# A change to a kernel

A Trainium2 kernel in raw Bass. Each change is traced through the code before it is run; then its result is given, and at the end why.

## The inputs

The reference program's inputs, by name, type and shape:

~~~text
x: float32 [8, 512, 512]
ctx_2048: float32 [8, 64, 512]
mask_BxS2_ik0: int32 [8, 64]
g_xattn: float32 [1]
g_ffn: float32 [1]
L0_xattn_Wq: float32 [512, 512]
L0_xattn_bq: float32 [512]
L0_xattn_Wk: float32 [512, 512]
L0_xattn_bk: float32 [512]
L0_xattn_Wv: float32 [512, 512]
L0_xattn_bv: float32 [512]
L0_xattn_Wo: float32 [512, 512]
L0_xattn_bo: float32 [512]
L0_xattn_ln_gamma: float32 [512]
L0_xattn_ln_beta: float32 [512]
L0_xattn_residual_scale: float32 []
L0_ffn_gate_w: float32 [2048, 512]
L0_ffn_gate_b: float32 [2048]
L0_ffn_val_w: float32 [2048, 512]
L0_ffn_val_b: float32 [2048]
L0_ffn_out_w: float32 [512, 2048]
L0_ffn_out_b: float32 [512]
~~~

## The kernel

This version passes the check below. Parts that the changes do not touch are left out, as marked.

~~~python
import math
from contextlib import ExitStack
import concourse.bass as bass
from concourse import mybir
F32 = mybir.dt.float32
F16 = mybir.dt.float16
I32 = mybir.dt.int32
ALU = mybir.AluOpType
ACT = mybir.ActivationFunctionType
AX = mybir.AxisListType.X
P = 128
EPS = 1e-5
# ... lines 13 to 18 left out
HALF = 1536.0
# ... lines 20 to 25 left out
        self.sem, self.per = sem, per
    def count(self, row, n):
        return row * self.per + n
def build(nc, x, ctx_in, mask, g_x, g_f, Wq, bq, Wk, bk, Wv, bv, Wo, bo, ln_g, ln_b, res_scale,
          gate_w, gate_b, val_w, val_b, out_w, out_b, out):
    B, S, D = x.shape
    T = ctx_in.shape[1]
    F = gate_w.shape[0]
    NH = 16
    HD = D // NH
    KC = D // P
    FC = F // P
    NT = S // P
    CW = 512
    NCH = F // CW
    HPC = P // HD
    NPAIR = NH // 2
# ... lines 43 to 45 left out
    es = ExitStack()
    with es:
        es.enter_context(nc.allow_non_contiguous_dma(reason="small tables"))
        def sb(name, shape, dt=F32):
            return es.enter_context(nc.sbuf_tensor(name, shape, dt))
        def sem(name):
            return es.enter_context(nc.semaphore(name))
        def per_row(name, per):
            return Signal(sem(name), per)
# ... lines 55 to 70 left out
        def room(n, k=1):
            return arena[:, n * KC * D:(n + k) * KC * D]
        gs = room(0, 2).rearrange("p (t f) -> p t f", t=2)
        vs = room(2, 2).rearrange("p (t f) -> p t f", t=2)
        probs = room(4, 2).rearrange("p (j s) -> p j s", j=NPAIR)
        qT = room(6).rearrange("p (k s) -> p k s", k=KC)
# ... lines 77 to 79 left out
        cT_hi, cT_lo = high_low(7)
        hT_hi, hT_lo = high_low(8)
        resid = room(9).rearrange("p (t d) -> p t d", t=NT)
# ... lines 83 to 89 stand in the diff
        wq_hi, wq_lo, wo_hi, wo_lo = (sb(n, [P, KC, D], F16) for n in ("wq_hi", "wq_lo", "wo_hi", "wo_lo"))
        gate_bias = sb("gate_bias", [P, F])
        val_bias = sb("val_bias", [P, F])
        bo_b = sb("bo_b", [P, D])
        gamma_b = sb("gamma_b", [P, D])
# ... lines 95 to 102 stand in the diff
        xqT = sb("xqT", [P, 2, KC, P], F16)
        hidT = sb("hidT", [P, FC, P], F16)
        eye = sb("eye", [P, P])
        eye16 = sb("eye16", [P, P], F16)
        ones = sb("ones", [P, P])
        bq_c = sb("bq_c", [P, KC])
# ... lines 109 to 117 left out
        down_q = sb("down_q", [P, 1])
# ... lines 119 to 127 left out
        round_c = sb("round_c", [P, 2])
        minus_half = sb("minus_half", [P, 1])
        stats = sb("stats", [P, NT, 3, 6])
        mv = sb("mv", [P, NT, 3, 2])
        var_e = sb("var_e", [P, 3, NT])
        rstd = sb("rstd", [P, 3, NT])
# ... lines 134 to 140 left out
        hmax = sb("hmax", [P, NT, 2])
        hg = sb("hg", [P, NT])
# ... lines 143 to 152 stand in the diff
            return ap.bitcast(F16).rearrange("p (n two) -> p n two", two=2)[:, :, 0]
        s_tab = sem("tables_loaded")
# ... lines 155 to 157 left out
        s_zero = sem("blocks_zeroed")
# ... lines 159 to 173 left out
        s_met_sp, s_met_dve, s_met_pool = (sem(f"{e}_waits_met") for e in ("sync", "vector", "pool"))
# ... lines 175 to 179 left out
        mask_set = per_row("mask_set", 1)
        st1 = per_row("ln1_stats", NT)
        ag1 = per_row("ln1_mean_var", NT)
        ve1 = per_row("ln1_var_eps", NT)
        rs1 = per_row("ln1_rstd", NT)
        sh1 = per_row("ln1_shift", NT)
        h_ready = per_row("ln1_out", NT)
        h_tr = per_row("h_transposed", NT)
        hi_ready = per_row("hT_high_ready", NT)
        lo_ready = per_row("hT_low_ready", NT)
        q_done = per_row("q_product", KC)
        qT_ready = per_row("qT_ready", KC)
# ... lines 192 to 202 stand in the diff
        ln_ag = per_row("ln23_mean_var", 2 * NT)
# ... lines 204 to 207 left out
        x1_ready = per_row("x1_ready", NT)
# ... lines 209 to 213 left out
        xq_ready = per_row("x_rounded", NT)
        res_ready = per_row("resid_ready", NT)
        xq_tr = per_row("xq_transposed", NT)
        xqT_ready = per_row("xqT_ready", NT)
        g_done = per_row("gate_product", NT * NCH)
        v_done = per_row("val_product", NT * NCH)
        g_out = per_row("gate_copied", NT * NCH)
        v_out = per_row("val_copied", NT * NCH)
        silu_done = per_row("silu_done", NT * 2)
        hid_ready = per_row("hidden_ready", NT * 2)
        hm_ready = per_row("hidden_max", NT * 2)
        hg_ready = per_row("hidden_gamma", NT)
        hr_ready = per_row("hidden_gamma_inverse", NT)
        hs_ready = per_row("hidden_scales", NT)
        hq_ready = per_row("hidden_rounded", NT * 2)
        hid_tr = per_row("hidden_transposed", NT * 2)
        hidT_ready = per_row("hidT_ready", NT * 2)
        o_done = per_row("out_product", NT)
        y_ready = per_row("y_ready", NT)
        y_stored = [per_row(f"y_stored{t}", 16) for t in range(NT)]
        def wait(eng, signal, row, n):
            value = signal.count(row, n)
            if isinstance(value, int) and value <= 0:
                return
            eng.wait_ge(signal.sem, value)
        def wait_alone(eng, met, signal, row, n):
# ... lines 240 to 254 stand in the diff
            def bcast(ap, n):
                return ap.rearrange("(a n) -> a n", a=1).to_broadcast([P, n])
            sp.dma_start(blocks(ctx_raw), ctx_in.rearrange("b t d -> (b t) d")
# ... lines 258 to 277 left out
            sp.wait_ge(s_kv, 2)
            sp.dma_start(kT_dram.rearrange("p m b t -> p (m b t)"), kT_all).then_inc(s_kvd, 16)
            sp.dma_start(v_dram.rearrange("(r p) n -> p r n", p=P), blocks(v_all)).then_inc(s_kvd, 16)
            sp.wait_ge(s_wtr, W_GROUPS)
# ... lines 282 to 302 stand in the diff
                    if t >= 2 and att:
                        residual_x(a, t - 2)
                    if t == 0 and att:
                        wait_alone(sp, s_met_sp, sc_done, a - 1, NPAIR)
# ... lines 307 to 321 stand in the diff
            rows(sp, body)
            for t in range(NT):
                wait(sp, y_stored[t], B - 1, 16)
        @block.gpsimd
        def _(pool):
# ... lines 327 to 329 left out
            G.affine_select(out=eye[:], in_=eye[:], compare_op=ALU.not_equal, fill=1.0, base=0,
                            pattern=[[-1, P]], channel_multiplier=1).then_inc(s_eye, 1)
            pool.wait_ge(s_eye, 2)
            G.tensor_copy(eye16[:], eye[:]).then_inc(s_eye, 1)
# ... lines 334 to 339 stand in the diff
                                       bass.bass_isa.ReduceOp.max).then_inc(s_amax, 1)
            pool.wait_ge(s_const, 1)
            def update(row, t):
                wait(pool, xt_loaded[t % 2], row, 16 * (t // 2 + 1))
                G.tensor_tensor(xres[:, t % 2, :], xres[:, t % 2, :], beta_b[:], ALU.add).then_inc(xres_ready.sem, 1)
                for k in range(2):
# ... lines 346 to 370 stand in the diff
                    if ffn:
                        for h in range(2):
                            wait(pool, silu_done, b, 2 * t + h + 1)
                            wait(pool, v_out, b, NCH * t + 2 * h + 2)
# ... lines 375 to 391 stand in the diff
            A = nc.scalar
            act.wait_ge(s_tab, 16 * N_TABLES)
            A.activation(tanh_x[:], gates[:, 0:1], ACT.Tanh)
            A.activation(tanh_f[:], gates[:, 1:2], ACT.Tanh).then_inc(s_tanh, 1)
            for n, raw in enumerate((gate_raw, val_raw, out_raw)):
                act.wait_ge(s_wrec, n + 1)
                for c in range(W_CHUNKS):
# ... lines 399 to 423 stand in the diff
                    A.activation(xa[:, t % 2, :], xa[:, t % 2, :], ACT.Identity, scale=rstd[:, 0, t:t + 1],
                                 bias=shift1[:, t:t + 1]).then_inc(h_ready.sem, 1)
# ... lines 426 to 490 stand in the diff
            V = nc.vector
            step = [0]
            def then(ins):
                step[0] += 1
                ins.then_inc(s_step, 1)
# ... lines 496 to 506 stand in the diff
                then(V.tensor_scalar(one, src, -FMAX, -LIM, ALU.is_lt, ALU.mult))
                V.tensor_tensor(y, y, one, ALU.add)
                then(V.tensor_scalar(fin, src, 0.0, 0.0, ALU.mult, ALU.is_equal))
                then(V.copy_predicated(y, fin, src))
# ... lines 511 to 562 left out
            for n, raw in enumerate((gate_raw, val_raw, out_raw)):
# ... lines 564 to 573 left out
                for c in range(W_CHUNKS):
                    dve.wait_ge(s_wround, W_CHUNKS * n + c + 1)
                    cols = raw[:, c * F:(c + 1) * F]
                    V.tensor_scalar(cols, cols, ROUND + 1.0, ROUND - 1.0, ALU.min, ALU.max).then_inc(s_wclip, 1)
                if n == 0:
                    dve.wait_ge(s_kvd, 32)
                for g in range(W_GROUPS):
                    dve.wait_ge(s_wtr, W_GROUPS * n + g + 1)
# ... lines 582 to 618 stand in the diff
                    n = 2 * t + k + 1
                    V.bn_stats(stats[:, t, 1 + k, :], src).then_inc(ln_stat.sem, 1)
# ... lines 621 to 625 left out
                def delta_stats(row, t):
                    wait(dve, wo_done, row, t + 1)
                    V.scalar_tensor_tensor(out=delta[:], in0=psA[0][:], scalar=rs_down[:, 0:1], in1=bo_b[:],
                                           op0=ALU.mult, op1=ALU.add).then_inc(d_ready.sem, 1)
                    wait(dve, d_ready, row, t + 1)
                    mean_var(row, t, 0, delta[:])
                def new_x(row, t):
                    V.scalar_tensor_tensor(out=delta[:], in0=delta[:], scalar=mv[:, t, 1, 0:1], in1=gamma_b[:],
                                           op0=ALU.subtract, op1=ALU.mult).then_inc(sd_ready.sem, 1)
# ... lines 635 to 647 stand in the diff
                                    apply_absolute_value=True).then_inc(xm_ready.sem, 1)
# ... lines 649 to 659 left out
                def x_stats(t):
                    wait(dve, xa_loaded[t % 2], c, 16 * (t // 2 + 1))
                    V.bn_stats(stats[:, t, 0, :], xa[:, t % 2, :]).then_inc(st1.sem, 1)
                    wait_alone(dve, s_met_dve, st1, c, t + 1)
                    V.bn_aggr(mv[:, t, 0, :], stats[:, t, 0, :]).then_inc(ag1.sem, 1)
                    wait(dve, ag1, c, t + 1)
                    V.tensor_scalar(var_e[:, 0, t:t + 1], mv[:, t, 0, 1:2], EPS, None, ALU.add).then_inc(ve1.sem, 1)
                def x_shift(t):
                    wait(dve, rs1, c, t + 1)
                    V.scalar_tensor_tensor(out=shift1[:, t:t + 1], in0=mv[:, t, 0, 0:1], scalar=-1.0,
                                           in1=rstd[:, 0, t:t + 1], op0=ALU.mult, op1=ALU.mult).then_inc(sh1.sem, 1)
# ... lines 671 to 719 stand in the diff
            M = nc.tensor
# ... lines 721 to 751 left out
            for n, raw in enumerate((gate_raw, val_raw, out_raw)):
# ... lines 753 to 756 left out
                for g in range(W_GROUPS):
# ... lines 758 to 762 left out
                    for i in range(8):
                        if n < 2:
                            k, r = g // 2, 8 * (g % 2) + i
                            src = codes[:, r * D + k * P:r * D + (k + 1) * P]
                        else:
                            k, r = 2 * g + i // KC, i % KC
                            src = codes[:, r * F + k * P:r * F + (k + 1) * P]
# ... lines 770 to 776 stand in the diff
                    if i == 0:
                        wait(pe, xqT_ready, b, t + 1)
                    for ps, w, done, used in ((psG[i % 2], wg, g_done, g_out), (psV[i % 2], wv, v_done, v_out)):
                        if n > 2:
                            wait(pe, used, b, n - 2)
                        for k in range(KC):
# ... lines 783 to 811 stand in the diff
                    for n, (lhsT, rhs) in enumerate(pairs):
                        ins = M.matmul(ps[:], lhsT, rhs, start=(n == 0), stop=(n == len(pairs) - 1))
                    return ins
                def query(m):
                    if m == 0:
                        wait(pe, lo_ready, a, NT)
                    if m == 1:
                        wait(pe, d_ready, b, 2)
                    if m >= 2:
                        wait(pe, qT_ready, a, m - 1)
                    cols = slice(m * P, (m + 1) * P)
                    products(psA[(m + 1) % 2], [(w[:, k, cols], h[:, k, :]) for k in range(KC)
                                                for w, h in ((wq_hi, hT_hi), (wq_hi, hT_lo), (wq_lo, hT_hi))]
                             ).then_inc(q_done.sem, 1)
                def scores(j):
                    m, r = j // 2, (j % 2) * 2 * HD
                    if j == 0:
                        wait(pe, qT_ready, a, KC)
                        wait(pe, kv_loaded, a, 16 * 6)
                        if pre:
                            wait(pe, lo_ready, c, 1)
                    if j == 1:
                        wait(pe, d_ready, b, 3)
                    if j >= 2:
# ... lines 836 to 862 stand in the diff
                             ).then_inc(wo_done.sem, 1)
                def h_transpose(t):
                    wait(pe, h_ready, c, t + 1)
# ... lines 866 to 938 stand in the diff
W_GROUPS = 8
# ... lines 940 to 943 left out
def kernel(**inputs):
# ... lines 945 to 948 left out
    arrays, args = {}, []
    for name in _INS:
        a = np.atleast_1d(np.ascontiguousarray(inputs[name]))
        arrays[f"in_{name}"] = a
        args.append(nc.dram_tensor(f"in_{name}", a.shape, mybir.dt.from_np(a.dtype), kind="ExternalInput").ap())
# ... lines 954 to 957 left out
~~~

## The check

Each version is built for the chip and then run in the instruction-level simulator with its race detector on. The run must end, and the outputs must be finite and agree with the reference within bounds. A version can fail by a data race, a semaphore race, a deadlock, NaN or inf, wrong values, a read of memory that it has not written, or a refusal by the build. The simulator fills memory that was never written with NaN and refuses most reads of bytes that still belong to an earlier tile.

## Change 1, to the kernel above

~~~diff
--- before.py
+++ after.py
@@ -83,7 +83,7 @@
         xa = room(10)[:, 0:2 * D].rearrange("p (t d) -> p t d", t=2)
         xres = room(10)[:, 2 * D:].rearrange("p (t d) -> p t d", t=2)
         xq32 = room(11)[:, 0:2 * D].rearrange("p (t d) -> p t d", t=2)
-        den = room(11)[:, 2 * D:].rearrange("p (t d) -> p t d", t=2)
+        c_tok = room(11)[:, 2 * D:].rearrange("p (t d) -> p t d", t=2)
         gate_raw, val_raw, out_raw = room(0, 4), room(4, 4), room(0, 4)
         wq_raw, wo_raw = room(8), room(9)
         nan_a, nan_b = area(3), area(4)
@@ -95,8 +95,8 @@
         beta_b = sb("beta_b", [P, D])
         outb_b = sb("outb_b", [P, D])
         kcur = sb("kcur", [P, KC, 2 * T])
-        vcur = sb("vcur", [P, NPAIR, 2 * HD])
-        den_ones = sb("den_ones", [P, 2 * HD])
+        vcur = sb("vcur", [P, NPAIR, 2 * HD + 2])
+        den_inv = sb("den_inv", [P, NT, NH])
         delta = sb("delta", [P, D])
         x1 = sb("x1", [P, D])
         x1c = sb("x1c", [P, D])
@@ -143,10 +143,11 @@
         hr = sb("hr", [P, NT])
         hscale = sb("hscale", [P, NT])
         oscale = sb("oscale", [P, NT])
-        bank = [es.enter_context(nc.psum_tensor(f"bank{i}", [P, CW], F32)) for i in range(8)]
+        psum = es.enter_context(nc.psum_tensor("psum", [P, 8 * CW], F32))
+        bank = [psum[:, i * CW:(i + 1) * CW] for i in range(8)]
         psG, psV, psA = bank[0:2], bank[2:4], bank[4:6]
         psT, psO = bank[6], bank[7]
-        psPV = [(psA[0], psA[1]), (psV[0], psV[1])]
+        psPV = psum[:, 4 * CW:6 * CW].rearrange("p (j n) -> p j n", j=NPAIR)
         def half(b):
             return b[:, :].bitcast(F16)
         def low(ap):
@@ -192,11 +193,12 @@
         sc_done = per_row("scores_product", NPAIR)
         p_ready = per_row("exp_ready", NPAIR)
         p_clip = per_row("exp_bounded", NPAIR // 2)
-        pv_done = per_row("pv_product", KC)
-        den_ready = per_row("denominators_inverse", KC)
-        c_ready = per_row("attention_output", KC)
-        ch_ready = per_row("cT_high_ready", KC)
-        cl_ready = per_row("cT_low_ready", KC)
+        pv_done = per_row("pv_product", NT)
+        den_ready = per_row("denominators_inverse", NT)
+        c_ready = per_row("attention_output", NT)
+        c_tr = per_row("attention_output_transposed", NT)
+        ch_ready = per_row("cT_high_ready", NT)
+        cl_ready = per_row("cT_low_ready", NT)
         wo_done = per_row("wo_product", NT)
         d_ready = per_row("delta_ready", NT)
         ln_stat = per_row("ln23_stats", 2 * NT)
@@ -240,15 +242,17 @@
             wait(eng, signal, row, n)
             eng.sem_inc(met, 1)
         block = es.enter_context(nc.Block())
-        def before(row, t):
-            return (row, t) if t else (row - 1, NT)
+        def ahead(row, t, n):
+            return row + (t + n) // NT, (t + n) % NT
         def rows(eng, body):
-            body(-2, False, False, True)
-            body(-1, False, True, True)
-            with eng.Fori(0, B - 2) as b:
-                body(b, True, True, True)
-            body(B - 2, True, True, False)
-            body(B - 1, True, False, False)
+            body(-2, False, False, False, True)
+            body(-1, False, False, True, True)
+            body(0, False, True, True, True)
+            with eng.Fori(1, B - 2) as b:
+                body(b, True, True, True, True)
+            body(B - 2, True, True, True, False)
+            body(B - 1, True, True, False, False)
+            body(B, True, False, False, False)
         SETUP_BANKS = 6
         @block.sync
         def _(sp):
@@ -282,21 +286,17 @@
             sp.dma_start(out_raw.rearrange("p (r n) -> p r n", n=F),
                          out_w.rearrange("(r p) n -> p r n", p=P)).then_inc(s_wt[2], 16)
             sp.wait_ge(s_kvd, 32)
-            sp.wait_ge(s_zero, 1)
+            sp.wait_ge(s_zero, 3)
             def residual_x(row, t):
-                if t >= 2:
-                    wait_alone(sp, s_met_sp, x1_ready, row, t - 1)
-                else:
-                    wait_alone(sp, s_met_sp, x1_ready, row - 1, NT + t - 1)
+                last, u = ahead(row, t, -2)
+                wait_alone(sp, s_met_sp, x1_ready, last, u + 1)
                 sp.dma_start(xres[:, t % 2, :], x[row, t * P:(t + 1) * P, :]).then_inc(xt_loaded[t % 2].sem, 16)
-            def body(b, ffn, att, pre):
+            def body(b, prev, ffn, att, pre):
                 a, c = b + 1, b + 2
                 for t in range(NT):
                     if pre:
-                        if t >= 2:
-                            wait_alone(sp, s_met_sp, h_tr, c, t - 1)
-                        else:
-                            wait_alone(sp, s_met_sp, h_tr, c - 1, NT + t - 1)
+                        last, u = ahead(c, t, -2)
+                        wait_alone(sp, s_met_sp, h_tr, last, u + 1)
                         sp.dma_start(xa[:, t % 2, :], x[c, t * P:(t + 1) * P, :]).then_inc(xa_loaded[t % 2].sem, 16)
                     if t < 2 and ffn:
                         residual_x(b, t + 2)
@@ -307,15 +307,13 @@
                         for i in range(HPC):
                             sp.dma_start(kcur[HD * i:HD * (i + 1), :, (i % 2) * T:(i % 2 + 1) * T],
                                          kT_dram[HD * i:HD * (i + 1), :, a, :]).then_inc(kv_loaded.sem, 16)
-                        wait_alone(sp, s_met_sp, pv_done, a - 1, KC)
+                        wait_alone(sp, s_met_sp, pv_done, a - 1, NT)
                         for e in range(2):
                             src = v_dram.rearrange("(b t) (j e d) -> b t j e d", t=T, e=2, d=HD)
                             sp.dma_start(vcur[e * T:(e + 1) * T, :, e * HD:(e + 1) * HD],
                                          src[a, :, :, e, :]).then_inc(kv_loaded.sem, 16)
-                    if ffn and t:
-                        store(b, t - 1)
-                if ffn:
-                    store(b, NT - 1)
+                    if (t < 2 and prev) or (t >= 2 and ffn):
+                        store(*ahead(b, t, -2))
             def store(b, t):
                 wait_alone(sp, s_met_sp, y_ready, b, t + 1)
                 sp.dma_start(out[b, t * P:(t + 1) * P, :], resid[:, t, :]).then_inc(y_stored[t].sem, 16)
@@ -334,6 +332,10 @@
             G.memset(kcur[:], 0.0)
             G.memset(minus_half[:], -0.5)
             G.memset(vcur[:], 0.0).then_inc(s_zero, 1)
+            pool.wait_ge(s_zero, 1)
+            for e in range(2):
+                G.memset(vcur[e * T:(e + 1) * T, :, 2 * HD + e:2 * HD + e + 1], 1.0).then_inc(s_zero, 1)
+            pool.wait_ge(s_zero, 3)
             for n in range(3):
                 pool.wait_ge(s_amax1, n + 1)
                 G.partition_all_reduce(amax[:, n:n + 1], amax1[:, n:n + 1], P,
@@ -346,25 +348,23 @@
                     wait(pool, ln_ve, row, 2 * t + k + 1)
                     G.tensor_tensor(rstd[:, 1 + k, t:t + 1], var_e[:, 1 + k, t:t + 1], minus_half[:],
                                     ALU.pow).then_inc(ln_rs.sem, 1)
-                if t >= 2:
-                    wait_alone(pool, s_met_pool, xq_tr, row, t - 1)
-                else:
-                    wait_alone(pool, s_met_pool, xq_tr, row - 1, NT + t - 1)
+                last, u = ahead(row, t, -2)
+                wait_alone(pool, s_met_pool, xq_tr, last, u + 1)
                 wait_alone(pool, s_met_pool, xs_ready, row, t + 1)
                 G.tensor_scalar(xq32[:, t % 2, :], x1c[:], xscale[:, t:t + 1], ROUND, ALU.mult,
                                 ALU.add).then_inc(xq_ready.sem, 1)
                 wait(pool, y_stored[t], row - 1, 16)
                 G.tensor_tensor(resid[:, t, :], x1[:], outb_b[:], ALU.add).then_inc(res_ready.sem, 1)
-            def body(b, ffn, att, pre):
+            def body(b, prev, ffn, att, pre):
                 a, c = b + 1, b + 2
                 if att:
                     wait(pool, p_ready, a - 1, NPAIR)
                     G.tensor_copy(scur[:, 0:1], att_scale[:, bass.ds(a, 1)])
                     G.tensor_copy(scur[:, 1:2], att_bias[:, bass.ds(a, 1)]).then_inc(mask_set.sem, 1)
                 for t in range(NT):
-                    if ffn and t < NT - 1:
-                        update(b, t + 1)
-                    if pre and t < NT - 1:
+                    if (ffn and t < NT - 1) or (att and t == NT - 1):
+                        update(*ahead(b, t, 1))
+                    if pre:
                         wait(pool, ve1, c, t + 1)
                         G.tensor_tensor(rstd[:, 0, t:t + 1], var_e[:, 0, t:t + 1], minus_half[:],
                                         ALU.pow).then_inc(rs1.sem, 1)
@@ -375,17 +375,6 @@
                             cols = slice(h * F // 2, (h + 1) * F // 2)
                             G.tensor_tensor(vs[:, t % 2, cols], gs[:, t % 2, cols], vs[:, t % 2, cols],
                                             ALU.mult).then_inc(hid_ready.sem, 1)
-                    if att and t == NT - 1:
-                        for g in range(KC):
-                            wait(pool, ch_ready, a, g + 1)
-                            G.tensor_tensor(cT_lo[:, g, :], den[:, g % 2, :], cT_hi[:, g, :],
-                                            ALU.subtract).then_inc(cl_ready.sem, 1)
-                    if pre and t == NT - 1:
-                        wait(pool, ve1, c, t + 1)
-                        G.tensor_tensor(rstd[:, 0, t:t + 1], var_e[:, 0, t:t + 1], minus_half[:],
-                                        ALU.pow).then_inc(rs1.sem, 1)
-                    if att and t == NT - 1:
-                        update(a, 0)
             rows(pool, body)
         @block.scalar
         def _(act):
@@ -399,25 +388,23 @@
                     cols = raw[:, c * F:(c + 1) * F]
                     A.activation(cols, cols, ACT.Identity, scale=wrec[:, n:n + 1],
                                  bias=round_c[:, 0:1]).then_inc(s_wround, 1)
-            def body(b, ffn, att, pre):
+            def body(b, prev, ffn, att, pre):
                 a, c = b + 1, b + 2
-                def silu(t):
-                    for h in range(2):
-                        cols = slice(h * F // 2, (h + 1) * F // 2)
-                        wait(act, g_out, b, NCH * t + 2 * h + 2)
-                        A.activation(gs[:, t % 2, cols], gs[:, t % 2, cols],
-                                     ACT.Silu).then_inc(silu_done.sem, 1)
-                def quant(t):
-                    wait(act, hs_ready, b, t + 1)
+                def silu(t, h):
+                    cols = slice(h * F // 2, (h + 1) * F // 2)
+                    wait(act, g_out, b, NCH * t + 2 * h + 2)
+                    A.activation(gs[:, t % 2, cols], gs[:, t % 2, cols], ACT.Silu).then_inc(silu_done.sem, 1)
+                def quant(row, t):
+                    wait(act, hs_ready, row, t + 1)
                     for h in range(2):
                         cols = slice(h * F // 2, (h + 1) * F // 2)
                         A.activation(gs[:, t % 2, cols], vs[:, t % 2, cols], ACT.Identity,
                                      scale=hscale[:, t:t + 1], bias=round_c[:, 0:1]).then_inc(hq_ready.sem, 1)
-                def hidden_T(t):
-                    for h, src in enumerate((psT, psG[0])):
-                        wait(act, hid_tr, b, 2 * t + h + 1)
+                def hidden_T(row, t):
+                    for h in range(2):
+                        wait(act, hid_tr, row, 2 * t + h + 1)
                         A.activation(hidT[:, h * FC // 2:(h + 1) * FC // 2, :].rearrange("p k n -> p (k n)"),
-                                     half(src), ACT.Identity,
+                                     half(psO), ACT.Identity,
                                      bias=round_c[:, 1:2]).then_inc(hidT_ready.sem, 1)
                 def norm(t):
                     wait(act, sh1, c, t + 1)
@@ -426,65 +413,54 @@
                 def h_high(t):
                     wait(act, h_tr, c, t + 1)
                     A.copy(hT_hi[:, :, t * P:(t + 1) * P],
-                           psA[1][:, :].rearrange("p (k n) -> p k n", k=KC)).then_inc(hi_ready.sem, 1)
+                           psA[1].rearrange("p (k n) -> p k n", k=KC)).then_inc(hi_ready.sem, 1)
+                def query(m):
+                    wait(act, q_done, a, m + 1)
+                    A.activation(qT[:, m, :], psA[(m + 1) % 2][:], ACT.Identity, scale=down_q[:, 0:1],
+                                 bias=bq_c[:, m:m + 1]).then_inc(qT_ready.sem, 1)
                 def exps(js):
                     for j in js:
                         wait(act, sc_done, a, j + 1)
                         A.activation(probs[:, j, :], psA[(j + 1) % 2][:], ACT.Exp, scale=scur[:, 0:1],
                                      bias=scur[:, 1:2]).then_inc(p_ready.sem, 1)
-                def c_high(g):
-                    wait(act, c_ready, a, g + 1)
-                    if g == 0:
+                def c_high(t):
+                    wait(act, c_tr, a, t + 1)
+                    if t == 0:
                         wait(act, wo_done, b, NT)
-                    A.copy(cT_hi[:, g, :], den[:, g % 2, :]).then_inc(ch_ready.sem, 1)
-                if att:
-                    for m in range(KC):
-                        wait(act, q_done, a, m + 1)
-                        A.activation(qT[:, m, :], psA[(m + 1) % 2][:], ACT.Identity, scale=down_q[:, 0:1],
-                                     bias=bq_c[:, m:m + 1]).then_inc(qT_ready.sem, 1)
-                if ffn:
-                    silu(0)
-                if pre:
-                    norm(0)
-                    h_high(0)
-                if att:
-                    wait(act, mask_set, a, 1)
-                    exps(range(0, NPAIR // 2))
-                if ffn:
-                    quant(0)
-                if att:
-                    exps(range(NPAIR // 2, NPAIR))
-                if ffn:
-                    silu(1)
-                if pre:
-                    norm(1)
-                if ffn:
-                    hidden_T(0)
-                if pre:
-                    h_high(1)
-                if ffn:
-                    quant(1)
-                    silu(2)
-                if pre:
-                    norm(2)
-                if ffn:
-                    hidden_T(1)
-                if pre:
-                    h_high(2)
-                if ffn:
-                    quant(2)
-                    silu(3)
-                if att:
-                    for g in range(KC):
-                        c_high(g)
-                if ffn:
-                    hidden_T(2)
-                if pre:
-                    norm(3)
-                    h_high(3)
-                if ffn:
-                    quant(3)
-                    hidden_T(3)
+                    A.copy(cT_hi[:, :, t * P:(t + 1) * P],
+                           psT.rearrange("p (k n) -> p k n", k=KC)).then_inc(ch_ready.sem, 1)
+                for t in range(NT):
+                    if att and t == 0:
+                        for m in range(KC - 1):
+                            query(m)
+                    last = ahead(b, t, -1)
+                    down = prev if t == 0 else ffn
+                    if att and t == 1:
+                        wait(act, mask_set, a, 1)
+                        exps(range(0, NPAIR // 2))
+                    if down:
+                        quant(*last)
+                    if att and t == 0:
+                        query(KC - 1)
+                    if att and t == 1:
+                        exps(range(NPAIR // 2, NPAIR))
+                    if att and t == 2:
+                        c_high(0)
+                    if ffn:
+                        silu(t, 0)
+                    if att and t == 2:
+                        c_high(1)
+                    if down:
+                        hidden_T(*last)
+                    if att and t == 2:
+                        c_high(2)
+                    if ffn:
+                        silu(t, 1)
+                    if att and t == 2:
+                        c_high(3)
+                    if pre:
+                        norm(t)
+                        h_high(t)
             rows(act, body)
         @block.vector
         def _(dve):
@@ -496,11 +472,7 @@
                 dve.wait_ge(s_step, step[0])
             V.memset(ones[:], 1.0)
             V.memset(round_c[:, 0:1], ROUND)
-            V.memset(round_c[:, 1:2], -HALF)
-            V.memset(den_ones[0:T, HD:2 * HD], 0.0)
-            V.memset(den_ones[T:P, 0:HD], 0.0)
-            V.memset(den_ones[0:T, 0:HD], 1.0)
-            then(V.memset(den_ones[T:P, HD:2 * HD], 1.0))
+            then(V.memset(round_c[:, 1:2], -HALF))
             def clean(y, src, one, two):
                 fin = two.bitcast(I32)
                 V.tensor_scalar(y, src, FMAX, LIM, ALU.is_gt, ALU.mult)
@@ -582,37 +554,40 @@
                     src = half(bank[g % SETUP_BANKS])
                     V.tensor_scalar(ternary[:, (n * W_GROUPS + g) * 1024:(n * W_GROUPS + g + 1) * 1024], src,
                                     -HALF, None, ALU.add).then_inc(s_wcopy, 1)
-            def body(b, ffn, att, pre):
+            def body(b, prev, ffn, att, pre):
                 a, c = b + 1, b + 2
                 def gate_val(t, n):
                     cols = slice(n * CW, (n + 1) * CW)
                     count = NCH * t + n + 1
+                    if n == 0:
+                        last, u = ahead(b, t, -2)
+                        wait(dve, hid_tr, last, 2 * u + 2)
                     wait(dve, g_done, b, count)
                     V.scalar_tensor_tensor(out=gs[:, t % 2, cols], in0=psG[n % 2][:], scalar=dgs[:, t:t + 1],
                                            in1=gate_bias[:, cols], op0=ALU.mult, op1=ALU.add).then_inc(g_out.sem, 1)
                     wait(dve, v_done, b, count)
                     V.scalar_tensor_tensor(out=vs[:, t % 2, cols], in0=psV[n % 2][:], scalar=dvs[:, t:t + 1],
                                            in1=val_bias[:, cols], op0=ALU.mult, op1=ALU.add).then_inc(v_out.sem, 1)
-                def hidden_scale(t):
+                def hidden_scale(row, t):
                     for h in range(2):
-                        wait(dve, hid_ready, b, 2 * t + h + 1)
+                        wait(dve, hid_ready, row, 2 * t + h + 1)
                         V.tensor_reduce(hmax[:, t, h:h + 1], vs[:, t % 2, h * F // 2:(h + 1) * F // 2], AX, ALU.max,
                                         apply_absolute_value=True).then_inc(hm_ready.sem, 1)
-                    wait(dve, hm_ready, b, 2 * t + 2)
+                    wait(dve, hm_ready, row, 2 * t + 2)
                     V.tensor_scalar(hg[:, t:t + 1], hmax[:, t, 0:1], hmax[:, t, 1:2], QEPS, ALU.max,
                                     ALU.max).then_inc(hg_ready.sem, 1)
-                    wait(dve, hg_ready, b, t + 1)
+                    wait(dve, hg_ready, row, t + 1)
                     V.reciprocal(hr[:, t:t + 1], hg[:, t:t + 1]).then_inc(hr_ready.sem, 1)
                     V.tensor_scalar(oscale[:, t:t + 1], hg[:, t:t + 1], deq[:, 2:3], None, ALU.mult)
-                    wait(dve, hr_ready, b, t + 1)
+                    wait(dve, hr_ready, row, t + 1)
                     V.tensor_scalar(hscale[:, t:t + 1], hr[:, t:t + 1], QMAX, None, ALU.mult).then_inc(hs_ready.sem, 1)
-                def result(t):
-                    wait(dve, o_done, b, t + 1)
-                    wait(dve, res_ready, b, t + 1)
+                def result(row, t):
+                    wait(dve, o_done, row, t + 1)
+                    wait(dve, res_ready, row, t + 1)
                     V.scalar_tensor_tensor(out=resid[:, t, :], in0=psO[:], scalar=oscale[:, t:t + 1],
                                            in1=resid[:, t, :], op0=ALU.mult, op1=ALU.add).then_inc(y_ready.sem, 1)
-                def xq_T(t):
-                    wait(dve, xq_tr, b, t + 1)
+                def xq_T(row, t):
+                    wait(dve, xq_tr, row, t + 1)
                     V.tensor_scalar(xqT[:, t % 2, :, :].rearrange("p k n -> p (k n)"), half(psT)[:, 0:D], -HALF, None,
                                     ALU.add).then_inc(xqT_ready.sem, 1)
                 def mean_var(row, t, k, src):
@@ -635,13 +610,15 @@
                     wait(dve, sd_ready, row, t + 1)
                     wait(dve, ln_rs, row, 2 * t + 1)
                     wait(dve, xres_ready, row, t + 1)
-                    wait(dve, res_ready, *before(row, t))
+                    last, u = ahead(row, t, -1)
+                    wait(dve, res_ready, last, u + 1)
                     V.scalar_tensor_tensor(out=x1[:], in0=delta[:], scalar=rstd[:, 1, t:t + 1], in1=xres[:, t % 2, :],
                                            op0=ALU.mult, op1=ALU.add).then_inc(x1_ready.sem, 1)
                     wait(dve, x1_ready, row, t + 1)
                     mean_var(row, t, 1, x1[:])
                 def input_scale(row, t):
-                    wait(dve, xq_ready, *before(row, t))
+                    last, u = ahead(row, t, -1)
+                    wait(dve, xq_ready, last, u + 1)
                     V.tensor_scalar(x1c[:], x1[:], mv[:, t, 2, 0:1], None, ALU.subtract).then_inc(xc_ready.sem, 1)
                     wait(dve, xc_ready, row, t + 1)
                     V.tensor_reduce(xmax[:, t:t + 1], x1c[:], AX, ALU.max,
@@ -671,49 +648,79 @@
                 def h_low(t):
                     wait(dve, hi_ready, c, t + 1)
                     V.tensor_tensor(hT_lo[:, :, t * P:(t + 1) * P],
-                                    psA[1][:, :].rearrange("p (k n) -> p k n", k=KC),
+                                    psA[1].rearrange("p (k n) -> p k n", k=KC),
                                     hT_hi[:, :, t * P:(t + 1) * P], ALU.subtract).then_inc(lo_ready.sem, 1)
                 def bound(i):
                     wait(dve, p_ready, a, 2 * i + 2)
                     both = probs[:, 2 * i:2 * i + 2, :]
                     V.tensor_scalar(both, both, EXP_HI, EXP_LO, ALU.min, ALU.max).then_inc(p_clip.sem, 1)
-                def attention_out(g):
-                    wait(dve, pv_done, a, g + 1)
-                    if g >= 2:
-                        wait(dve, cl_ready, a, g - 1)
-                    else:
-                        wait(dve, cl_ready, a - 1, KC + g - 1)
-                    V.reciprocal(den[:, g % 2, :], psPV[g % 2][1][:]).then_inc(den_ready.sem, 1)
-                    wait(dve, den_ready, a, g + 1)
-                    V.tensor_tensor(den[:, g % 2, :], psPV[g % 2][0][:], den[:, g % 2, :],
-                                    ALU.mult).then_inc(c_ready.sem, 1)
-                def slot(t, steps):
-                    for n in range(NCH):
-                        if ffn:
-                            gate_val(t, n)
-                        for on, do, *args in steps.get(n, ()):
-                            if on:
-                                do(*args)
-                if ffn:
-                    xq_T(0)
-                    delta_stats(b, 1)
-                slot(0, {0: [(ffn, new_x, b, 1)], 1: [(ffn, input_scale, b, 1)], 2: [(pre, x_stats, 0)],
-                         3: [(pre, x_shift, 0), (ffn, xq_T, 1), (pre, h_low, 0)]})
-                if ffn:
-                    delta_stats(b, 2)
-                slot(1, {0: [(ffn, new_x, b, 2)], 1: [(ffn, hidden_scale, 0)],
-                         2: [(ffn, input_scale, b, 2), (att, bound, 0)],
-                         3: [(pre, x_stats, 1), (att, bound, 1), (pre, x_shift, 1), (ffn, xq_T, 2),
-                             (att, bound, 2), (att, bound, 3), (ffn, result, 0), (pre, h_low, 1)]})
-                if ffn:
-                    delta_stats(b, 3)
-                slot(2, {0: [(ffn, new_x, b, 3)], 1: [(ffn, hidden_scale, 1)], 2: [(ffn, input_scale, b, 3)],
-                         3: [(pre, x_stats, 2), (ffn, xq_T, 3), (pre, x_shift, 2), (ffn, result, 1), (pre, h_low, 2)]})
-                slot(3, {1: [(ffn, hidden_scale, 2)],
-                         3: [(att, attention_out, g) for g in range(KC)] + [
-                             (pre, x_stats, 3), (ffn, result, 2), (pre, x_shift, 3), (att, delta_stats, a, 0),
-                             (ffn, hidden_scale, 3), (att, new_x, a, 0), (pre, h_low, 3), (att, input_scale, a, 0),
-                             (ffn, result, 3)]})
+                def attention_out(t):
+                    wait(dve, pv_done, a, t + 1)
+                    V.reciprocal(den_inv[:, t, :].rearrange("p (j e) -> p j e", e=2),
+                                 psPV[:, :, 2 * HD:2 * HD + 2]).then_inc(den_ready.sem, 1)
+                    last, u = ahead(a, t, -2)
+                    wait(dve, c_tr, last, u + 1)
+                    wait(dve, den_ready, a, t + 1)
+                    V.tensor_tensor(c_tok[:, t % 2, :].rearrange("p (j e d) -> p j e d", e=2, d=HD),
+                                    psPV[:, :, 0:2 * HD].rearrange("p j (e d) -> p j e d", e=2),
+                                    den_inv[:, t, :].rearrange("p (j e a) -> p j e a", e=2, a=1)
+                                    .to_broadcast([P, NPAIR, 2, HD]), ALU.mult).then_inc(c_ready.sem, 1)
+                def c_low(t):
+                    wait(dve, ch_ready, a, t + 1)
+                    cols = slice(t * P, (t + 1) * P)
+                    V.tensor_tensor(cT_lo[:, :, cols], psT.rearrange("p (k n) -> p k n", k=KC), cT_hi[:, :, cols],
+                                    ALU.subtract).then_inc(cl_ready.sem, 1)
+                for t in range(NT):
+                    nxt, last, older = (ahead(b, t, n) for n in (1, -1, -2))
+                    update = att if t == NT - 1 else ffn
+                    scale = prev if t == 0 else ffn
+                    done = prev if t < 2 else ffn
+                    out_now = att and t == 2
+                    if update:
+                        delta_stats(*nxt)
+                    if ffn:
+                        gate_val(t, 0)
+                    if out_now:
+                        attention_out(0)
+                    if done:
+                        result(*older)
+                    if update:
+                        new_x(*nxt)
+                    if scale:
+                        hidden_scale(*last)
+                    if ffn:
+                        gate_val(t, 1)
+                    if out_now:
+                        c_low(0)
+                        attention_out(1)
+                    if update:
+                        input_scale(*nxt)
+                    if ffn:
+                        gate_val(t, 2)
+                    if out_now:
+                        c_low(1)
+                        attention_out(2)
+                    if att and t == 1:
+                        bound(0)
+                        bound(1)
+                    if pre:
+                        x_stats(t)
+                    if ffn:
+                        gate_val(t, 3)
+                    if out_now:
+                        c_low(2)
+                        attention_out(3)
+                    if pre:
+                        x_shift(t)
+                    if att and t == 1:
+                        bound(2)
+                        bound(3)
+                    if out_now:
+                        c_low(3)
+                    if update:
+                        xq_T(*nxt)
+                    if pre:
+                        h_low(t)
             rows(dve, body)
         @block.tensor
         def _(pe):
@@ -770,7 +777,7 @@
                         ins = M.transpose(half(bank[g % SETUP_BANKS])[:, i * P:(i + 1) * P], src, eye16[:])
                     ins.then_inc(s_wtr, 1)
             pe.wait_ge(s_wcopy, 3 * W_GROUPS)
-            def body(b, ffn, att, pre):
+            def body(b, prev, ffn, att, pre):
                 a, c = b + 1, b + 2
                 def gate_val(t, i):
                     n = NCH * t + i + 1
@@ -783,29 +790,27 @@
                             ins = M.matmul(ps[:], xqT[:, t % 2, k, :], w[:, k, i * CW:(i + 1) * CW],
                                            start=(k == 0), stop=(k == KC - 1))
                         ins.then_inc(done.sem, 1)
-                def xq_transpose(t):
-                    wait(pe, xq_ready, b, t + 1)
+                def xq_transpose(row, t):
+                    wait(pe, xq_ready, row, t + 1)
                     codes = low(xq32[:, t % 2, :])
                     for k in range(KC):
                         ins = M.transpose(half(psT)[:, k * P:(k + 1) * P], codes[:, k * P:(k + 1) * P], eye16[:])
                     ins.then_inc(xq_tr.sem, 1)
-                def down(t):
+                def hidden_transpose(row, t, h):
                     codes = low(gs[:, t % 2, :])
-                    for h, ps in enumerate((psT, psG[0])):
-                        wait(pe, hq_ready, b, 2 * t + h + 1)
-                        if h == 0:
-                            wait(pe, xqT_ready, b, min(t + 3, NT))
-                        if h == 1:
-                            wait(pe, g_out, b, NCH * min(t + 1, NT - 1) + 3)
-                        for i in range(FC // 2):
-                            k = h * FC // 2 + i
-                            ins = M.transpose(half(ps)[:, i * P:(i + 1) * P], codes[:, k * P:(k + 1) * P], eye16[:])
-                        ins.then_inc(hid_tr.sem, 1)
-                    if t:
-                        wait(pe, y_ready, b, t)
+                    wait(pe, hq_ready, row, 2 * t + h + 1)
+                    if h == 0:
+                        last, u = ahead(row, t, -1)
+                        wait(pe, y_ready, last, u + 1)
+                    else:
+                        wait(pe, hidT_ready, row, 2 * t + 1)
+                    for i in range(FC // 2):
+                        k = h * FC // 2 + i
+                        ins = M.transpose(half(psO)[:, i * P:(i + 1) * P], codes[:, k * P:(k + 1) * P], eye16[:])
+                    ins.then_inc(hid_tr.sem, 1)
+                def down(row, t):
+                    wait(pe, hidT_ready, row, 2 * t + 2)
                     for k in range(FC):
-                        if k % (FC // 2) == 0:
-                            wait(pe, hidT_ready, b, 2 * t + k // (FC // 2) + 1)
                         ins = M.matmul(psO[:], hidT[:, k, :], wo2[:, k, :], start=(k == 0), stop=(k == FC - 1))
                     ins.then_inc(o_done.sem, 1)
                 def products(ps, pairs):
@@ -836,27 +841,30 @@
                         wait(pe, p_ready, a, j - 1)
                     M.matmul(psA[(j + 1) % 2][:], kcur[r:r + 2 * HD, m, :], qT[r:r + 2 * HD, m, :],
                              start=True, stop=True).then_inc(sc_done.sem, 1)
-                def weighted(g):
-                    if g == 0:
+                def weighted(t):
+                    if t == 0:
                         wait(pe, d_ready, b, NT)
                         if pre:
-                            wait(pe, lo_ready, c, 3)
+                            wait(pe, lo_ready, c, 2)
                         wait(pe, p_clip, a, NPAIR // 2)
-                    if g == 1 and ffn:
-                        wait(pe, v_out, b, NT * NCH)
-                    if g >= 2:
-                        wait(pe, c_ready, a, g - 1)
-                    values, sums = psPV[g % 2]
-                    for e in range(2):
-                        M.matmul(values[e * 2 * HD:(e + 1) * 2 * HD, :], vcur[:, 2 * g + e, :], probs[:, 2 * g + e, :],
-                                 start=True, stop=True)
-                    for e in range(2):
-                        ins = M.matmul(sums[e * 2 * HD:(e + 1) * 2 * HD, :], den_ones[:], probs[:, 2 * g + e, :],
+                    else:
+                        wait(pe, c_ready, a, t)
+                    for j in range(NPAIR):
+                        ins = M.matmul(psPV[:, j, 0:2 * HD + 2], probs[:, j, t * P:(t + 1) * P], vcur[:, j, :],
                                        start=True, stop=True)
                     ins.then_inc(pv_done.sem, 1)
+                def c_transpose(t):
+                    wait(pe, c_ready, a, t + 1)
+                    if t:
+                        wait(pe, cl_ready, a, t)
+                    else:
+                        wait(pe, xqT_ready, b, NT - 1)
+                    for k in range(KC):
+                        ins = M.transpose(psT[:, k * P:(k + 1) * P], c_tok[:, t % 2, k * P:(k + 1) * P], eye[:])
+                    ins.then_inc(c_tr.sem, 1)
                 def project(row, t):
                     if t == 0:
-                        wait(pe, cl_ready, row, KC)
+                        wait(pe, cl_ready, row, NT)
                     rows_t = slice(t * P, (t + 1) * P)
                     products(psA[0], [(o[:, k, rows_t], w[:, k, :]) for k in range(KC)
                                       for o, w in ((cT_hi, wo_hi), (cT_hi, wo_lo), (cT_lo, wo_hi))]
@@ -866,73 +874,48 @@
                     for k in range(KC):
                         ins = M.transpose(psA[1][:, k * P:(k + 1) * P], xa[:, t % 2, k * P:(k + 1) * P], eye[:])
                     ins.then_inc(h_tr.sem, 1)
-                if ffn:
-                    xq_transpose(0)
-                    project(b, 1)
-                if att:
-                    query(0)
-                    query(1)
-                for i in range(NCH):
-                    if ffn:
-                        gate_val(0, i)
-                    if att and i < 2:
-                        query(2 + i)
-                if ffn:
-                    xq_transpose(1)
-                if pre:
-                    if att:
-                        wait(pe, qT_ready, a, KC)
-                    h_transpose(0)
-                if ffn:
-                    if att:
-                        wait(pe, qT_ready, a, KC)
-                    else:
-                        wait(pe, d_ready, b, 2)
-                    project(b, 2)
-                for i in range(NCH):
-                    if ffn:
-                        gate_val(1, i)
-                    if att:
-                        scores(2 * i)
-                        scores(2 * i + 1)
-                if ffn:
-                    xq_transpose(2)
-                    down(0)
-                if pre:
-                    if att:
-                        wait(pe, p_ready, a, NPAIR)
-                    wait(pe, lo_ready, c, 1)
-                    h_transpose(1)
-                if ffn:
-                    if att:
-                        wait(pe, p_ready, a, NPAIR)
-                    else:
-                        wait(pe, d_ready, b, 3)
-                    project(b, 3)
+                for t in range(NT):
+                    nxt, last = ahead(b, t, 1), ahead(b, t, -1)
+                    update = att if t == NT - 1 else ffn
+                    finish = prev if t == 0 else ffn
+                    if update:
+                        if t == 1 and att:
+                            wait(pe, qT_ready, a, KC)
+                        if t == 2 and att:
+                            wait(pe, p_ready, a, NPAIR)
+                        if t == 3:
+                            wait(pe, c_ready, a, NT)
+                        project(*nxt)
                     for i in range(NCH):
-                        gate_val(2, i)
-                    xq_transpose(3)
-                    down(1)
-                if pre:
-                    wait(pe, lo_ready, c, 2)
-                    h_transpose(2)
-                if ffn:
-                    for i in range(NCH):
-                        gate_val(3, i)
-                if att:
-                    for g in range(KC):
-                        weighted(g)
-                if ffn:
-                    down(2)
-                if att:
-                    project(a, 0)
-                if pre:
-                    if att:
-                        wait(pe, c_ready, a, 3)
-                    wait(pe, lo_ready, c, 3)
-                    h_transpose(3)
-                if ffn:
-                    down(3)
+                        if ffn:
+                            gate_val(t, i)
+                        if att and t == 0:
+                            query(i)
+                        if att and t == 1:
+                            scores(2 * i)
+                            scores(2 * i + 1)
+                        if att and t == 2:
+                            weighted(i)
+                            if i:
+                                c_transpose(i - 1)
+                        if finish and i >= 2:
+                            hidden_transpose(*last, i - 2)
+                    if att and t == 2:
+                        c_transpose(NT - 1)
+                    if pre:
+                        if att and t == 0:
+                            wait(pe, qT_ready, a, KC)
+                        if att and t == 1:
+                            wait(pe, p_ready, a, NPAIR)
+                        if att and t == 2:
+                            wait(pe, c_ready, a, NT)
+                        h_transpose(t)
+                    if update:
+                        if att and t == 2:
+                            wait(pe, cl_ready, a, NT)
+                        xq_transpose(*nxt)
+                    if finish:
+                        down(*last)
             rows(pe, body)
 N_TABLES = 14
 W_CHUNKS = 4
~~~

### Trace

1. The diff in order.
 - `den` becomes `c_tok` in the second half of `room(11)`.
 - `vcur` gains two columns per pair; `den_ones` goes and `den_inv` comes.
 - One `psum` tensor is cut into `bank[0..7]`; `psPV` is a view over banks 4 and 5.
 - `pv_done`, `den_ready`, `c_ready`, `ch_ready` and `cl_ready` count per token block; `c_tr` is new.
 - `rows` gets a `prev` flag and a trailing `body(B)`.
 - Sync: stores lag two slots, and the `s_zero` wait is 3.
 - Pool: ones columns are added and the `cT_lo` block is removed.
 - ACT: new order, with `hidden_T` reading `psO`.
 - DVE: new order, token-wise `attention_out`, `c_low`.
 - PE: token-wise `weighted`, `c_transpose`, hidden transposes into `psO`, `down` one slot late; waits such as `lo_ready, c, 1` before `h_transpose(1)` are gone.

2. Shapes. `h_transpose` fills one 512-column bank with KC blocks of 128, so D=512, KC=4, HD=32, NPAIR=8. The `xa` loads and one-bank query outputs fit NT=4, and two halves `e*T:(e+1)*T` fill 128 partitions, so T=64. `psPV` spans 1024 columns over 8 pairs, 128 each; each matmul writes 66 of them, pairs 0-3 in bank 4 and 4-7 in bank 5, so none crosses a bank. Each has `start=True, stop=True`. The Trainium skill on PSUM says such a start clears bits over the bank, not data, so neighbouring pairs keep their finished values.

3. Do the 66 columns mean the right thing? `vcur[e*T:(e+1)*T, :, 2 * HD + e]` is 1 for half e and 0 elsewhere, so columns 64 and 65 are the two heads' sums. The DMA fills only `e*HD:(e+1)*HD`. Pool waits `s_zero` 1 before the ones and sync waits 3 before its loads; PE reaches `vcur` after `kv_loaded` 96. No byte is unwritten.

4. New DVE operands. The reciprocal reads [P,8,2] over two banks; the product reads PSUM [P,8,2,32] against a broadcast of `den_inv` in SBUF, one PSUM tensor input only. `c_low` likewise has one. `den_ready` separates the reciprocal from its use. `c_tok` slot t%2 is protected by `c_tr` of t-2. Net SBUF growth is 64 bytes per partition.

5. Bank 6 (`psT`). In slot 2 `c_transpose(0)` waits `xqT_ready, b, NT - 1`, covering token blocks 0-2, all transposed so far. Later ones wait `cl_ready, a, t`, and `c_low` waits `ch_ready`, so ACT and DVE reads are serial. `xq_transpose(b,3)` waits `cl_ready, a, NT`. At b=-1 that wait is skipped because `update` is false in slot 2. Does `xq_transpose(0,0)` in slot 3 then overwrite `psT` early? `project(0,0)` runs first and waits `cl_ready, row, NT`. Closed.

6. Bank 7 (`psO`). Half 0 waits `y_ready` of the previous block, half 1 waits `hidT_ready` 2t+1, `down` waits 2t+2, and `result` waits `o_done`. For (0,0) the count is -1*4+4=0 and is skipped. Rewriting `hidT` follows `hid_tr`, whose transpose followed `y_ready` and hence the previous `down`.

7. Banks 4 and 5. `query(0)` waits `lo_ready, a, NT`, `query(1)` `d_ready, b, 2`; `project(b,2)` waits `qT_ready` 4; `project(b,3)` waits `p_ready` 8; `weighted(0)` waits `d_ready` 4, `lo_ready` 2 and `p_clip`; `h_transpose(2)` and `project(a,0)` wait `c_ready` 4. With no attention, `project(b,2)` follows `xq_transpose(b,1)`, whose `xq_ready` descends from `d_ready`.

8. At b=-2, can `h_transpose(1)` overwrite bank 5 while `h_low(0)` reads it? PE waits only `h_ready, c, 2`. That comes from `norm(1)`, which waits `sh1` 2; DVE issues `x_shift(1)` after `h_low(0)`. The Trainium skill on PSUM calls the VectorE queue strict FIFO, so `sh1` 2 carries the end of `h_low(0)`. The same chain covers slot 3 after slot 2. Ordered, though indirectly.

9. gs and vs. `gate_val(t,0)` on DVE waits `hid_tr` 2u+2 of block t-2 before overwriting that buffer; those transposes ran on PE in slot t-1, and `hid_tr` implies the quantising read of `vs`. Row start: block (b-1,2) gives `hid_tr` 6, issued in slot 3. PE's n=1,2 reuse of psG/psV follows `xqT_ready, b, 1`, which DVE issues after the previous row's last gate reads.

10. Deadlock, slot 2 of a middle row. PE: `project(b,3)`, gate 0, `weighted(0)`, gate 1, then `weighted(1)` needs `c_ready` 1. DVE: `delta_stats(b,3)`, gate 0, `attention_out(0)` gives it. DVE then does `result(b,0)` (from `down` in slot 1), `new_x`, `hidden_scale(b,1)` (Pool's slot 1), gate 1, `c_low(0)`. ACT has `quant(b,1)`, then `c_high(0)`, fed by `c_transpose(0)`. DVE `attention_out(1)` gives `c_ready` 2; PE does `weighted(2)`, `c_transpose(1)`, hidden half 0. ACT `silu(2,0)` needs `g_out` 10, already given, then `c_high(1)`. PE i=3 needs `g_out` 10 and `c_ready` 3; `c_transpose(2)` needs `cl_ready` 2. Hidden half 1 needs ACT's first `hidden_T`, which follows `c_high(1)`. `c_high(2)` releases `c_low(2)` and `attention_out(3)`; `silu(2,1)` has its `g_out` 12 by then, and `c_high(3)` follows. No cycle.

11. Slots 0 and 1. Slot 0: PE `query(2)` precedes hidden half 0, and ACT does queries 0-2 before `quant(b-1,3)`, so half 0 is fed; `query(3)` follows on both sides. Slot 1: exps 0-3, `quant(b,0)`, exps 4-7; `scores(5)` needs `p_ready` 4 and half 0 needs `quant`; half 1 comes after `scores(7)`, which needs `p_ready` 6. Both drain.

12. Sync and Pool. `store(b-1,2)` is issued in slot 0 and Pool's `update(b,2)` needs it in slot 1; `store(b-1,3)` in slot 1, needed in slot 2. Slot 3's `update(a,0)` needs `store(b,0)` from slot 2. Pool's `ve1` for slot t follows `update`, whose inputs DVE gives earlier in the same slot.

13. Ends. `body(B)` gives `hidden_scale`, `quant`, transposes and `down` for (B-1,3), `result` for (B-1,2) and (B-1,3), and their stores, so the final `y_stored` waits are met. Setting `prev` false in `body(0)` drops nothing real.

14. Forecast. The riskiest access is `h_transpose` writing bank 5 with no `lo_ready` wait; it closes through `wait(act, sh1, c, t + 1)` and DVE order. No hazard remains in the printed lines; the residual doubt is the builder's view of the single 16 KiB PSUM tensor and the left-out setup lines. A pass is expected.

Verdict before the run: it passes the check (chance of passing: 77 in 100).

### Result

The version passed the check.

## Why change 1 passed

A near version deadlocked:

~~~text
DeadlockException: Deadlock detected!
simulate(): machine quiescent with 11 timeline(s) still parked — deadlock:
  Core 0: PE waits for ACT, ACT waits for PE.
  The program has branches, so an instruction said to be still to come may never run.
  Core 0: PE is stuck at I-5825 (FusedRegOps, just before kernel.py:805): hidden_rounded (Sem185) is 6 and must be >= 7. ACT I-1050 (Activation, kernel.py:401) would add 1, but comes 2 instructions after I-1042, where ACT is stuck; 25 more instructions would add to it.
[cut]
~~~

From that version to this one:

~~~diff
--- before.py
+++ after.py
@@ -415,4 +415,8 @@
                     A.copy(hT_hi[:, :, t * P:(t + 1) * P],
                            psA[1].rearrange("p (k n) -> p k n", k=KC)).then_inc(hi_ready.sem, 1)
+                def query(m):
+                    wait(act, q_done, a, m + 1)
+                    A.activation(qT[:, m, :], psA[(m + 1) % 2][:], ACT.Identity, scale=down_q[:, 0:1],
+                                 bias=bq_c[:, m:m + 1]).then_inc(qT_ready.sem, 1)
                 def exps(js):
                     for j in js:
@@ -428,8 +432,6 @@
                 for t in range(NT):
                     if att and t == 0:
-                        for m in range(KC):
-                            wait(act, q_done, a, m + 1)
-                            A.activation(qT[:, m, :], psA[(m + 1) % 2][:], ACT.Identity, scale=down_q[:, 0:1],
-                                         bias=bq_c[:, m:m + 1]).then_inc(qT_ready.sem, 1)
+                        for m in range(KC - 1):
+                            query(m)
                     last = ahead(b, t, -1)
                     down = prev if t == 0 else ffn
@@ -439,4 +441,6 @@
                     if down:
                         quant(*last)
+                    if att and t == 0:
+                        query(KC - 1)
                     if att and t == 1:
                         exps(range(NPAIR // 2, NPAIR))
~~~

The near version broke in slot 0 of a row, where one ACT order must serve two PE needs. PE runs `query(i)` and then, from `i >= 2`, `hidden_transpose(*last, i - 2)`. So `query(2)` is issued, half 0 of the hidden transpose next, and `query(3)` only after that.

Half 0 waits `hq_ready, row, 2 * t + h + 1`, which is 7 for block 3 of row 0. ACT raises that count in `quant(*last)`. In this version ACT runs `for m in range(KC - 1)`, three copies, then `quant(*last)`, then `query(KC - 1)`, so ACT never waits for the fourth product before feeding half 0.

The near version copied all KC = 4 query products before `quant`. ACT then waited for `q_done` 4, which PE could give only after half 0, while PE waited for `hq_ready` 7. The message shows this: `hidden_rounded` is 6 and must be >= 7, and ACT I-1050, which would add 1, comes 2 instructions after I-1042, where ACT is stuck. The message as cut does not print the wait of I-1042, but it says that ACT waits for PE: `quant` itself waits on DVE's `hs_ready`, and the wait on PE just before it is the fourth query copy's `q_done`.

The rule comes from the code and the message: both queues keep program order, so two waits, one on each queue, deadlock when each needs what the other queue issues behind the other wait. The Trainium skill on PSUM calls ScalarE's queue strict FIFO and says matmuls complete in program order.

The trace in hindsight. Step 11 decided it: "ACT does queries 0-2 before quant(b-1,3), so half 0 is fed; query(3) follows on both sides" is exactly the order that separates this version from the near one. Recounted: `kv_loaded` 16 * 6 = 96; SBUF growth 64 - 256 + 256 = 64 bytes per partition; `g_out` 4 * 2 + 2 = 10; `hid_tr` 2 * 2 + 2 = 6; `scores(7)` needs `p_ready` 6.

The open doubt of step 14, the builder's view of the single PSUM tensor and the left-out setup lines, is settled for the build and simulator only. On a chip: not run.

To carry over. When a change interleaves one stage's work into another stage's loop on two in-order engines, write both queues side by side for that slot and check that no wait on one needs an instruction issued behind a wait on the other that in turn needs an instruction issued behind the first wait, down to the last trip of each inner loop.
